# A change to a kernel

A Trainium2 kernel in Tile. Each change is traced through the code before it is run; then its result is given, and at the end why.

## The inputs

The reference program's inputs, by name, type and shape:

~~~text
L0_attn_x: float32 [16, 256, 128]
L0_attn_Wq: float32 [128, 128]
L0_attn_Wk: float32 [128, 128]
L0_attn_Wv: float32 [128, 128]
L0_attn_Wo: float32 [128, 128]
L0_ffn_Wr: float32 [8, 128]
L0_ffn_A: float32 [8, 64, 128]
L0_ffn_Bw: float32 [8, 128, 64]
L1_attn_Wq: float32 [128, 128]
L1_attn_Wk: float32 [128, 128]
L1_attn_Wv: float32 [128, 256]
L1_attn_Wg: float32 [128, 256]
L1_attn_Wo: float32 [256, 128]
L1_attn_gn_weight: float32 [64]
L1_ffn_Wqkv: float32 [6, 128, 3072]
L1_ffn_q_scale: float32 [6, 64]
L1_ffn_k_scale: float32 [6, 64]
L1_ffn_Wo: float32 [6, 1024, 128]
L1_ffn_ln_g: float32 [6, 128]
L1_ffn_ln_b: float32 [6, 128]
L1_ffn_W1: float32 [6, 128, 682]
L1_ffn_b1: float32 [6, 682]
L1_ffn_W2: float32 [6, 341, 128]
L1_ffn_b2: float32 [6, 128]
~~~

## The kernel

This version passes the check below. Parts that the changes do not touch are left out, as marked.

~~~python
import math
from contextlib import ExitStack
from functools import partial
import numpy as np
import concourse.bass as bass
import concourse.tile as tile
from concourse import mybir
from concourse._compat import with_exitstack
F32 = mybir.dt.float32
AF = mybir.ActivationFunctionType
ALU = mybir.AluOpType
AX = mybir.AxisListType
P = 128
NSEQ, T, D = 16, 256, 128
NPAIR = NSEQ // 2
# ... lines 16 to 20 left out
DEPTH, H2, D2, WIN = 6, 16, 64, 32
INNER = H2 * D2
FF = int(D * 4 * 2 / 3)
FFC = [(0, 128), (128, 128), (256, FF - 256)]
XW = WIN + T + 1
NVEC = 9
NRING = 8
def _tables():
# ... lines 29 to 33 left out
    qi = i[:, None] % WIN
    col = np.arange(2 * WIN)[None, :]
    band = (col >= qi) & (col <= qi + WIN)
    first = band & ((i[:, None] >= WIN) | (col >= WIN))
    band = np.where(np.stack([first, band], 1), 0.0, NEG)
# ... lines 39 to 50 left out
    for g in gam:
        for kt in range(2):
            rel = np.arange(kt * P, T)[None, :] - (kt * P + i)[:, None]
            rows.append(np.where(rel >= 0, g ** np.maximum(rel, 0), 0.0))
# ... lines 55 to 58 left out
    sc = base[:, None] ** ((t - T // 2) / (WIN // 2))[None, :]
# ... lines 60 to 62 left out
    tabs = np.stack([cos, sin]).transpose(3, 0, 1, 2, 4).reshape(WIN, -1)
    c["rot2"] = np.tile(tabs, (4, 1))
    e = np.arange(WIN)
    head, blk = e // 8, e % 8
    b8 = np.arange(8)
    gather = (i[:, None, None] // WIN == head[None, None, :]) & (blk[None, None, :] == b8[None, :, None])
# ... lines 69 to 72 left out
    before = (e[None, :] < e[:, None]).astype(np.float64).reshape(1, -1)
    c["before"] = np.broadcast_to(before, (P, NE * NE))
    return {k: np.ascontiguousarray(v, dtype=np.float32) for k, v in c.items()}
_EARLY = ["mask0", "rcos", "rsin", "decay", "expand", "before"]
_LATE = ["ident", "band", "gather"]
@with_exitstack
def kernel_body(ctx: ExitStack, tc: tile.TileContext, a: dict, widths: dict, out: bass.AP):
# ... lines 80 to 82 left out
    const = ctx.enter_context(tc.tile_pool(name="const", bufs=1))
    xres = ctx.enter_context(tc.tile_pool(name="xres", bufs=1))
    psum = dict(space=bass.MemoryType.PSUM)
    dram = ctx.enter_context(tc.tile_pool(name="dram", bufs=1, space=bass.MemoryType.DRAM))
    def bank(pool, name):
        return pool.tile([P, 512], F32, tag=pool.name, name=name)
    def load_consts(pool, names, array):
        whole = pool.tile([P, sum(widths[n] for n in names)], F32, name=f"c_{names[0]}")
        nc.scalar.dma_start(out=whole, in_=array)
        got, at = {}, 0
        for n in names:
            got[n] = whole[:, at : at + widths[n]]
            at += widths[n]
        return got
    c = load_consts(const, _LATE, a["late"])
# ... lines 98 to 101 left out
        ps = bank(ps_tr, f"tr_{name}")
# ... lines 103 to 105 left out
    def norm_stats(wk, src, name):
# ... lines 107 to 116 left out
        nc.gpsimd.tensor_tensor(nb, mv[:, :, 0], rs, ALU.mult)
        nc.gpsimd.tensor_scalar(nb, nb, -1.0, None, ALU.mult)
        return rs, nb
    def norm_apply(wk, src, rs, nb, name):
        kind = name[0] if name[0] == "a" else int(name[1:]) % 2
        z = wk.tile([P, 4, D], F32, tag=f"ln_z{kind}", bufs=1, name=f"z_{name}")
        for k in range(4):
            nc.scalar.activation(z[:, k, :], src[:, k, :], AF.Identity, bias=nb[:, k : k + 1], scale=rs[:, k : k + 1])
        return z
    class Pair:
        def __init__(self, g):
            self.g, self.pe, self.on = g, {}, None
        def prepare(self, w, wk):
# ... lines 130 to 141 stand in the diff
                nat = wk.tile([P, 512], F32, tag=f"a_{name}", bufs=1, name=f"nat_{name}{g}")
                nc.scalar.mul(nat, ps, scale)
                to = headed[name][g % 2]
                nc.sync.dma_start(out=to, in_=nat)
# ... lines 146 to 152 stand in the diff
            for k in range(4):
                nc.tensor.matmul(
                    ps[:, k * P : (k + 1) * P], lhsT=zT[:, k * P : (k + 1) * P], rhs=w["wv"], start=True, stop=True
                )
            self.vals = w["vals"]
            nc.scalar.copy(
                self.vals.rearrange("t k h d -> t (k h) d")[:, :, 0:D0], ps.rearrange("t (n d) -> t n d", d=D0)
            )
        def scores(self, s, ch):
            g, qT, kT = self.g, self.qT, self.kT
            self.ps = ps_s.tile([P, 4, 512], F32, tag="s", name=f"sa{g}_{s}{ch}")
            for tt in range(2):
                q0 = s * T + tt * P
                for r in range(4):
                    rows = slice(32 * r, 32 * r + 32)
                    nc.tensor.matmul(
                        self.ps[:, r, P : 3 * P] if tt else self.ps[:, r, 0:P],
                        lhsT=qT[rows, ch, q0 : q0 + P],
                        rhs=kT[rows, ch, s * T : s * T + (tt + 1) * P],
                        start=True,
                        stop=True,
                    )
# ... lines 175 to 181 stand in the diff
                    in1=w["mask0"][:, cols],
                    scale=-1.0,
                    scalar=-NEG,
                    op0=ALU.add,
                    op1=ALU.min,
                    accum_out=w["less"][s][:, tt, ch, r, D0 : D0 + 1],
                )
        def turn(self, w, s, ch):
            self.mt = bank(ps_tr, f"mt{self.g}_{s}{ch}")
            for tt in range(2):
# ... lines 192 to 228 left out
        def outputs(self, wk, s, ch):
# ... lines 230 to 233 left out
            pe = [self.pe.pop((s, ch, half)) for half in range(2)]
            for kt in range(2):
                for r in range(4):
                    e = pe[r // 2][:, :, r % 2, :]
                    nc.tensor.matmul(
                        ps[32 * r : 32 * r + 32, kt * P : T],
                        lhsT=self.vals[:, 2 * s + kt, 4 * ch + r, :],
                        rhs=e[:, 2, :] if kt else e[:, 0:2, :],
                        start=(kt == 0),
                        stop=(kt == 1),
                    )
            nc.scalar.copy(self.oT[:, ch, :], ps[:, 0:T])
# ... lines 246 to 252 stand in the diff
                for ch in range(4):
                    nc.tensor.transpose(ps[:, ch * P : (ch + 1) * P], oT[:, ch, tt * P : (tt + 1) * P], ident)
                def over(ps=ps, tt=tt):
                    p3 = ps.rearrange("t (h d) -> t h d", d=32)
                    rec = wk.tile([P, H0, 1], F32, tag="a_rec", name=f"rec{g}_{s}{tt}")
                    nc.vector.reciprocal(rec, p3[:, :, D0 : D0 + 1])
                    nc.vector.tensor_tensor(
                        on[:, 2 * s + tt, :].rearrange("t (h d) -> t h d", h=H0),
                        p3[:, :, 0:D0],
                        rec.to_broadcast([P, H0, D0]),
                        ALU.mult,
                    )
                yield over
        def project(self, w, wk):
# ... lines 267 to 279 stand in the diff
    def mixture(g, w, wk):
# ... lines 281 to 293 stand in the diff
        nc.tensor.matmul(pl[0:2, 0:NE], lhsT=zT[:, 0:512:T], rhs=w["wr"], start=True, stop=True)
        gate = small(NE, "gate")
        lg = small(NE, "lg")
        nc.scalar.copy(lg, pl[0:2, 0:NE])
        def choose():
            mine = lg[:, :, None].to_broadcast([2, NE, NE])
            other = lg[:, None, :].to_broadcast([2, NE, NE])
            gt, eq = small(NE * NE, "gt"), small(NE * NE, "eq")
            gt3 = gt.rearrange("p (e f) -> p e f", e=NE)
            eq3 = eq.rearrange("p (e f) -> p e f", e=NE)
            nc.vector.tensor_tensor(gt3, other, mine, ALU.is_gt)
            nc.vector.tensor_tensor(eq3, other, mine, ALU.is_equal)
            nc.vector.tensor_tensor(eq, eq, w["before"][0:2, :], ALU.mult)
            nc.vector.tensor_tensor(gt, gt, eq, ALU.add)
            rank, chosen = small(NE, "rank"), small(NE, "chosen")
            nc.vector.tensor_reduce(rank, gt3, AX.X, ALU.add)
            nc.vector.tensor_scalar(chosen, rank, TOPK - 0.5, None, ALU.is_lt)
            mx, ex, sm = small(1, "mx"), small(NE, "ex"), small(1, "sm")
            nc.vector.tensor_reduce(mx, lg, AX.X, ALU.max, negate=True)
            nc.scalar.activation(ex, lg, AF.Exp, bias=mx)
            nc.vector.tensor_tensor(ex, ex, chosen, ALU.mult)
# ... lines 315 to 327 stand in the diff
                pe[:, 2 * ch : 2 * ch + 2],
                lhsT=w["expand"][0:NE, ch * P : (ch + 1) * P],
                rhs=gT,
                start=True,
                stop=True,
            )
        gcol = wk.tile([P, 4, 2], F32, tag="m_gcol", name=f"gcol{g}")
        nc.scalar.copy(gcol.rearrange("p c s -> p (c s)"), pe[:, 0:8])
# ... lines 336 to 343 stand in the diff
                nc.tensor.matmul(
                    pm[:, s * P : (s + 1) * P],
                    lhsT=wag[:, s, ch, :],
                    rhs=w["wb"][:, ch, :],
# ... lines 348 to 372 stand in the diff
            for tt in range(2):
                at = s * T + tt * P
                nc.tensor.matmul(
                    ps[:, tt * T : (tt + 1) * T], lhsT=zT[:, at : at + P], rhs=w["wqk"], start=True, stop=True
                )
            t1 = wk.tile([P, 512], F32, tag="r_t1", name=f"t1r{g}_{s}")
            t1s.append(t1)
            def rotate(ps=ps, t1=t1, s=s):
                t2 = wk.tile([P, 512], F32, tag="r_t2", bufs=1, name=f"t2r{g}_{s}")
                nc.vector.tensor_tensor(t1, ps, w["rcos"], ALU.mult)
                half = "p (n s d) -> p n s d"
                nc.vector.tensor_tensor(
                    t2.rearrange(half, s=2, d=DK1 // 2),
                    ps.rearrange(half, s=2, d=DK1 // 2)[:, :, ::-1, :],
                    w["rsin"].rearrange(half, s=2, d=DK1 // 2),
                    ALU.mult,
                )
                nc.gpsimd.tensor_tensor(t1, t1, t2, ALU.add)
            yield rotate
        v = wk.tile([P, 4, 2 * D], F32, tag="r_v", bufs=1, name=f"vr{g}")
        gs = wk.tile([P, 4, 2 * D], F32, tag="r_g", bufs=1, name=f"gr{g}")
        def gated(k):
            ps = bank(ps_tr, f"pvg{g}_{k}")
            nc.tensor.matmul(ps, lhsT=zT[:, k * P : (k + 1) * P], rhs=w["wvg"], start=True, stop=True)
            nc.scalar.activation(gs[:, k, :], ps[:, 2 * D : 4 * D], AF.Tanh, scale=0.5)
            nc.scalar.copy(v[:, k, :], ps[:, 0 : 2 * D])
            return partial(
                nc.vector.scalar_tensor_tensor, gs[:, k, :], gs[:, k, :], 1.0, ps[:, 2 * D : 4 * D], ALU.add, ALU.mult
            )
        qks = []
        for k in range(4):
            yield gated(k)
            if k % 2:
                s = k // 2
                qk = wk.tile([P, 2, 2, P], F32, tag="r_qk", name=f"qk{g}_{s}")
# ... lines 408 to 414 stand in the diff
            for kt in range(2):
                for n in range(2):
                    rows = slice(DK1 * (2 * h2 + n), DK1 * (2 * h2 + n + 1))
                    nc.tensor.matmul(
                        pss[n][:, T : T + P] if kt else pss[n][:, 0:T],
                        lhsT=qks[s][rows, kt, 1, :],
                        rhs=qks[s][rows, 1, 0, :] if kt else qks[s][rows, :, 0, :],
                        start=True,
                        stop=True,
                    )
            def decayed():
                for n in range(2):
                    h = 2 * h2 + n
                    at = wk.tile([P, T + P], F32, tag="r_at", bufs=6, name=f"at{g}_{s}_{h}")
                    nc.vector.tensor_tensor(
                        at, pss[n][:, 0 : T + P], w["decay"][:, h * (T + P) : (h + 1) * (T + P)], ALU.mult
# ... lines 431 to 434 left out
        def weighed(s, tt):
# ... lines 436 to 447 left out
            if tt == 0:
                os_.append(
                    (
                        wk.tile([P, 2, T], F32, tag="r_o", name=f"ro{g}_{s}"),
                        wk.tile([P, 2, T], F32, tag="r_sq", bufs=1, name=f"sq{g}_{s}"),
                    )
                )
            ob, sq = os_[s]
            nc.scalar.activation(sq[:, tt, :], o[:, 0:T], AF.Square)
            nc.scalar.copy(ob[:, tt, :], o[:, 0:T])
            nc.gpsimd.tensor_tensor(ob[:, tt, :], ob[:, tt, :], gs[:, 2 * s + tt, :], ALU.mult)
        def normed(s):
            ob, sq = os_[s]
            ms = wk.tile([P, 8], F32, tag="r_ms", name=f"ms{g}_{s}")
            nc.vector.tensor_reduce(ms, sq.rearrange("p t (n d) -> p (t n) d", d=DV1), AX.X, ALU.add)
            nc.vector.tensor_scalar(ms, ms, 1.0 / DV1, EPS, ALU.mult, ALU.add)
            nc.gpsimd.tensor_tensor(ms, ms, mhalf[:, 0:8], ALU.pow)
            on = wk.tile([P, 4, P], F32, tag="r_on", name=f"onr{g}_{s}")
            nc.gpsimd.tensor_tensor(
                on.rearrange("p a (n d) -> p (a n) d", d=DV1),
                ob.rearrange("p t (n d) -> p (t n) d", d=DV1),
                ms[:, :, None].to_broadcast([P, 8, DV1]),
                ALU.mult,
            )
            ons.append(on)
        oT = wk.tile([P, 2, 512], F32, tag="r_oT", bufs=1, name=f"oTr{g}")
        yield raw(0, 0)
# ... lines 475 to 497 stand in the diff
                nc.tensor.matmul(
                    y[:, k * P : (k + 1) * P],
                    lhsT=oT[:, ch, k * P : (k + 1) * P],
                    rhs=w["wo1"][:, ch, :],
# ... lines 502 to 522 stand in the diff
        nc.gpsimd.memset(xt[:, :, 0 : WIN + 1], 0.0)
        xs.append(xt)
    def xs_halves(g, s):
        return (xs[g][0:64, s, WIN : WIN + T], xs[g][64:128, s, WIN + 1 : WIN + 1 + T])
    scaled = [dram.tile([P, 2, 2, 2, T], F32, name=f"rot{l}") for l in range(DEPTH)]
    def scale_tables(pool):
        qks = pool.tile([P, DEPTH, 2, 2], F32, tag="qks", bufs=1, name="qks")
        nc.scalar.dma_start(out=qks, in_=a["qks"].rearrange("p (l k h) -> p l k h", l=DEPTH, k=2))
        for l in range(DEPTH):
            for k in range(2):
                mine = pool.tile([P, 2, 2, T], F32, tag="rot", bufs=1, name=f"rot_l{l}_{k}")
# ... lines 534 to 536 left out
                for cs in range(2):
                    yield
                    sc = qks[:, l, k, ::-1] if cs else qks[:, l, k, :]
                    nc.gpsimd.tensor_tensor(
                        mine[:, cs], mine[:, cs], sc[:, :, None].to_broadcast([P, 2, T]), ALU.mult
                    )
                nc.sync.dma_start(out=scaled[l][:, :, k], in_=mine)
    kept = [dram.tile([P, 4, D], F32, name=f"kept{g}") for g in range(NPAIR)]
    xn = []
    with ExitStack() as early:
        xp = early.enter_context(tc.tile_pool(name="xp", bufs=1))
        ew = early.enter_context(tc.tile_pool(name="ew", bufs=1))
        for g in range(NPAIR):
            xt = xp.tile([P, 4, D], F32, name=f"xn{g}")
            nc.sync.dma_start(out=xt, in_=x_tok[g])
            xn.append(xt)
        w = load_consts(ew, _EARLY, a["early"])
        for name, shape, src in (
# ... lines 555 to 559 left out
            ("wa", [P, 4, D], a["wa"].rearrange("(c p) h -> p c h", p=P)),
            ("wb", [P, 4, D], a["wb"].rearrange("(c p) h -> p c h", p=P)),
            ("wqk", [P, 2 * P], a["wqk1"]),
            ("wvg", [P, 4 * P], a["wvg1"]),
            ("wo1", [P, 2, D], a["wo1"].rearrange("(c p) n -> p c n", p=P)),
# ... lines 565 to 574 left out
        for n in range(2):
            for kind in ("qT", "kT"):
# ... lines 577 to 583 left out
                w[kind].append(t)
        w["vals"] = ew.tile([P, 4, H0, 32], F32, name="vals")
        nc.gpsimd.memset(w["vals"][:, :, :, D0:], 0.0)
        nc.gpsimd.memset(w["vals"][:, :, :, D0 : D0 + 1], 1.0)
        w["less"] = []
        for n in range(2):
            t = ew.tile([P, 2, 4, 4, 32], F32, name=f"less{n}")
            nc.gpsimd.memset(t, 0.0)
            w["less"].append(t)
        nc.scalar.mul(w["gn"], w["gn"], 0.5)
        ps_s = early.enter_context(tc.tile_pool(name="ps_sa", bufs=1, **psum))
        ps_p = early.enter_context(tc.tile_pool(name="ps_pa", bufs=1, **psum))
        ps_tr = early.enter_context(tc.tile_pool(name="ps_ma", bufs=2, **psum))
# ... lines 597 to 635 stand in the diff
                pairs[0].maxima(w, wk, 0, 0, r)
            for n, (g, s, ch) in enumerate(steps):
                here = pairs[g]
                ahead = steps[n + 1] if n + 1 < len(steps) else None
                behind = steps[n - 1] if n else None
# ... lines 641 to 664 stand in the diff
                between()
                maxima(1)
                flush()
                if behind:
# ... lines 669 to 710 stand in the diff
    ps_tr = ps_m
    vecs = kc.tile([P, DEPTH, NVEC], F32, name="vecs")
    nc.scalar.dma_start(out=vecs, in_=a["vecs"].rearrange("p (l n) -> p l n", l=DEPTH))
    ring = []
    for n in range(NRING):
        t = kc.tile([P, 2, 2, WIN + T], F32, name=f"qk{n}")
        nc.gpsimd.memset(t[:, :, :, 0:WIN], 0.0)
        ring.append(t)
    band = c["band"]
    gather = c["gather"].rearrange("p (b m) -> p b m", b=8)
    vdr = [dram.tile([WIN + T, INNER], F32, name=f"vdr{n}") for n in range(2)]
    ndr = [dram.tile([2, H2, T], F32, name=f"ndr{n}") for n in range(2)]
    for n in range(2):
        nc.gpsimd.memset(ring[n][0:WIN, :, :, :], 0.0)
        nc.sync.dma_start(
            out=vdr[n][0:WIN, :].rearrange("t (k h n) -> t k h n", k=2, h=2), in_=ring[n][0:WIN, :, :, WIN:]
        )
    def load_qk(l, G):
        w = lw.tile([P, 2, 2, P], F32, tag=f"wqk{G}", name=f"wqk{l}_{G}")
        src = a["wqk2"][l].rearrange("d (g k h n) -> d g k h n", g=4, k=2, h=2)
        nc.sync.dma_start(out=w, in_=src[:, G])
        return w
    def load_rot(l):
        rot = lw.tile([P, 2, 2, 2, T], F32, tag="rot", name=f"rot{l}")
        nc.sync.dma_start(out=rot, in_=scaled[l])
        return rot
# ... lines 737 to 740 left out
    def load_o(l):
        w = kc.tile([P, 8, D], F32, tag="wo", name=f"wo{l}")
        nc.sync.dma_start(out=w, in_=a["wo2"][l].rearrange("p (c n) -> p c n", c=8))
        return w
    def load_ff(l):
        w1 = kc.tile([P, 2 * FF], F32, tag="w1", name=f"w1_{l}")
        w2 = kc.tile([P, 3, D], F32, tag="w2", name=f"w2_{l}")
        nc.sync.dma_start(out=w1, in_=a["w1"][l])
        nc.sync.dma_start(out=w2[:, 0:2, :], in_=a["w2"][l, 0:256].rearrange("(c p) n -> p c n", p=P))
        nc.sync.dma_start(out=w2[0 : FF - 256, 2, :], in_=a["w2"][l, 256:FF])
        return w1, w2
    class Unit:
        def __init__(self, u):
            self.u, self.l, self.q = u, u // NSEQ, u % NSEQ
            self.g, self.s = self.q // 2, self.q % 2
            self.qk = [ring[(4 * u + G) % NRING] for G in range(4)]
            self.sqs, self.t2, self.sms, self.pTs = [], [], [], {}
# ... lines 758 to 777 stand in the diff
        def norms(self):
            u = self.u
            nr = bank(ps_m, f"nr{u}")[:, 0:64]
            for b in range(8):
                for hf in range(2):
                    for G in range(4):
                        nc.tensor.matmul(
                            nr[32 * G : 32 * G + 32, :],
                            lhsT=gather[:, b, :],
                            rhs=self.sqs[G][:, :, hf, WIN * b : WIN * b + WIN],
                            start=(b == 0 and hf == 0),
                            stop=(b == 7 and hf == 1),
                        )
            rn = s2.tile([P, 64], F32, tag="rn", name=f"rn{u}")
# ... lines 792 to 795 left out
            nc.sync.dma_start(
                out=nd.rearrange("k h (b t) -> (h b) k t", t=WIN), in_=rn.rearrange("p (k t) -> p k t", k=2)
            )
            self.bc = s2.tile([P, 4, 2, T], F32, tag="bc", bufs=1, name=f"bc{u}")
# ... lines 800 to 805 left out
        def normalise(self, G):
            to = self.qk[G][:, :, :, WIN : WIN + T]
            nc.gpsimd.tensor_tensor(to, to, self.bc[:, G, :, None, :].to_broadcast([P, 2, 2, T]), ALU.mult)
        def values(self, tt):
            u, w = self.u, weights["v"]
            vn = s2.tile([P, 2, 512], F32, tag="vn", name=f"vn{u}_{tt}")
            cols = slice(WIN + tt * P, WIN + (tt + 1) * P)
# ... lines 813 to 817 left out
            nc.sync.dma_start(
                out=vd[WIN + tt * P : WIN + (tt + 1) * P, :], in_=vn.rearrange("t p n -> t (p n)")
            )
            if tt == 1:
                self.v = s2.tile([P, 8, 8, D2], F32, tag="v", name=f"v{u}")
                for p in range(2):
                    src = vd[0:64, p * 512 : (p + 1) * 512]
                    src = bass.AP(src.tensor, src.offset, [[INNER, 64], [WIN * INNER, 8], [1, 512]])
                    nc.sync.dma_start(out=self.v[64 * p : 64 * p + 64].rearrange("c b j d -> c b (j d)"), in_=src)
        def scores(self, hu, tt):
            u, qk = self.u, self.qk
            if tt == 0:
                self.ps = ps_s.tile([P, 2, 2, 2, 2, 2 * WIN], F32, tag="s", name=f"s{u}_{hu}")
            for G in range(4):
                for hf in range(2):
                    for b in range(4):
                        for r2 in range(2):
                            rows = slice(32 * (2 * hu + r2), 32 * (2 * hu + r2) + 32)
                            at = WIN * (4 * tt + b)
                            nc.tensor.matmul(
                                self.ps[32 * b : 32 * b + 32, r2, tt, G // 2, G % 2, :],
                                lhsT=qk[G][rows, 0, hf, WIN + at : 2 * WIN + at],
                                rhs=qk[G][rows, 1, hf, at : at + 2 * WIN],
                                start=(hf == 0),
                                stop=(hf == 1),
                            )
        def shifted(self, hu):
            u = self.u
            sm = s2.tile([P, 2, 2, 2, 2, 2 * WIN], F32, tag="sm", name=f"sm{u}_{hu}")
# ... lines 847 to 853 left out
            mx = s2.tile([P, 16], F32, tag="mx", name=f"mx{u}_{hu}")
            nc.vector.tensor_reduce(mx, s3, AX.X, ALU.max)
            nc.gpsimd.tensor_tensor(s3, s3, mx[:, :, None].to_broadcast([P, 16, 2 * WIN]), ALU.subtract)
            self.sms.append(sm)
# ... lines 858 to 860 left out
        def sums(self, hu):
            if hu == 0:
                self.rec = s2.tile([P, 4, 2, 2, 2], F32, tag="rec", name=f"rec{self.u}")
            su = s2.tile([P, 16], F32, tag="su", name=f"su{self.u}_{hu}")
# ... lines 865 to 870 left out
        def turn(self, hu, tt):
# ... lines 872 to 874 left out
            pT = s2.tile([P, 512], F32, tag="pT", bufs=3, name=f"pT{self.u}_{hu}{tt}")
            nc.scalar.copy(pT, pt)
            self.pTs[hu, tt] = pT
        def outputs(self, hu, tt):
            if hu == 0:
                self.o = ps_o.tile([P, 2, 8, D2], F32, tag="o", name=f"o{self.u}_{tt}")
            pT = self.pTs.pop((hu, tt))
            for j in range(4):
                for b in range(4):
                    for p in range(2):
                        rows = slice(64 * p, 64 * p + 64)
                        at = j * P + WIN * b
                        nc.tensor.matmul(
                            self.o[WIN * b : WIN * b + WIN, p, 4 * hu + j, :],
                            lhsT=pT[rows, at : at + WIN],
# ... lines 890 to 893 left out
        def finish(self, tt):
            self.on = s2.tile([P, 2, 4, P], F32, tag="on", bufs=1, name=f"on{self.u}_{tt}")
            nc.vector.tensor_tensor(
                self.on.rearrange("t p m (e d) -> t (p m e) d", e=2),
# ... lines 898 to 901 left out
                ALU.mult,
            )
        def turn_back(self, tt):
            if tt == 0:
                self.oT = s2.tile([P, 8, T], F32, tag="oT", bufs=1, name=f"oT{self.u}")
            for p in range(2):
                ot = bank(ps_m, f"ot{self.u}_{tt}{p}")
                for m in range(4):
                    nc.tensor.transpose(ot[:, m * P : (m + 1) * P], self.on[:, p, m, :], ident)
# ... lines 911 to 913 left out
        def project_out(self):
            y = bank(ps_m, f"y{self.u}")
            for ch in range(8):
                nc.tensor.matmul(
                    y[:, 0:T], lhsT=weights["o"][:, ch, :], rhs=self.oT[:, ch, :], start=(ch == 0), stop=(ch == 7)
                )
            for hf, dst in enumerate(xs_halves(self.g, self.s)):
                nc.vector.tensor_tensor(dst, dst, y[64 * hf : 64 * hf + 64, 0:T], ALU.add)
    def feed_forward(l, g):
# ... lines 923 to 925 left out
        def first():
            ps = bank(ps_m, f"fn{l}_{g}")
            for k in range(4):
                cols = slice(WIN + (k % 2) * P, WIN + (k % 2 + 1) * P)
                nc.tensor.transpose(ps[:, k * P : (k + 1) * P], xs[g][:, k // 2, cols], ident)
            nat = s2.tile([P, 4, D], F32, tag="f_nat", bufs=1, name=f"nat{l}_{g}")
            nc.scalar.copy(nat.rearrange("p k d -> p (k d)"), ps)
            st = s2.tile([P, 4, 6], F32, tag="ln_st", name=f"st_f{l}_{g}")
            mv = s2.tile([P, 4, 2], F32, tag="ln_mv", name=f"mv_f{l}_{g}")
# ... lines 935 to 937 left out
            rs = s2.tile([P, 4], F32, tag="rs", name=f"rs_f{l}_{g}")
# ... lines 939 to 941 left out
            if last:
                t["res"] = s2.tile([P, 4, D], F32, tag="f_res", bufs=1, name=f"res{g}")
                nc.sync.dma_start(out=t["res"], in_=kept[g])
        def centred():
            nat, mv, rs = t["nat"], t["mv"], t["rs"]
            z = t["z"] = s2.tile([P, 4, D], F32, tag="ln_z", name=f"z_f{l}_{g}")
            for k in range(4):
                nc.vector.tensor_scalar(
                    z[:, k, :], nat[:, k, :], mv[:, k, 0:1], rs[:, k : k + 1], ALU.subtract, ALU.mult
                )
        def second():
            t["zT"] = s2.tile([P, 512], F32, tag="f_zT", bufs=1, name=f"fz{l}_{g}")
# ... lines 954 to 956 left out
            t["h"] = s2.tile([P, 3, 512], F32, tag="f_h", bufs=1, name=f"fh{l}_{g}")
        def gated(n):
            f0, m = FFC[n]
            w1, zT = weights["ff"][0], t["zT"]
            pg = bank(ps_m, f"fg{l}_{g}{n}")
            nc.tensor.matmul(pg[0:m, :], lhsT=w1[:, FF + f0 : FF + f0 + m], rhs=zT, start=True, stop=True)
            gl = s2.tile([P, 512], F32, tag="f_gl", bufs=1, name=f"fgl{l}_{g}{n}")
# ... lines 964 to 966 left out
            nc.vector.scalar_tensor_tensor(
                t["h"][0:m, n, :], pa[0:m, :], vec[0:m, n : n + 1], gl[0:m, :], ALU.add, ALU.mult
            )
        def final():
            y = bank(ps_m, f"fy{l}_{g}")
            for n, (_, m) in enumerate(FFC):
                nc.tensor.matmul(
                    y, lhsT=weights["ff"][1][0:m, n, :], rhs=t["h"][0:m, n, :], start=(n == 0), stop=(n == 2)
                )
            end = s2.tile([P, 2, T], F32, tag="f_nat", bufs=1, name=f"end{g}") if last else None
            for hf in range(2):
                rows = slice(64 * hf, 64 * hf + 64)
                old = xs[g][rows, :, WIN + hf : WIN + hf + T]
# ... lines 980 to 996 left out
        return [first, centred, second, partial(gated, 0), gated_rest, final]
    weights = {}
    units = [Unit(u) for u in range(DEPTH * NSEQ)]
    later = []
    def step(i, of, *args):
        if 0 <= i < len(units):
            getattr(units[i], of)(*args)
    def filler():
        if later:
            later.pop(0)()
    def load(i, what, how, first=0):
        if 0 <= i < len(units) and units[i].q == first:
            weights[what] = how(units[i].l)
    def projected(i, G):
        step(i, "project", G)
        load(i + 1, ("qk", G), partial(load_qk, G=G))
    with tc.manual_schedule():
        for G in range(4):
            load(0, ("qk", G), partial(load_qk, G=G))
        load(0, "rot", load_rot)
        load(0, "v", load_v)
        for i in range(-2, len(units) + 1):
            load(i - 1, "o", load_o)
# ... lines 1020 to 1025 stand in the diff
            load(i + 2, "v", load_v)
# ... lines 1027 to 1035 stand in the diff
            step(i, "turn", 0, 0)
# ... lines 1037 to 1053 stand in the diff
            step(i, "outputs", 1, 0)
            step(i, "finish", 0)
# ... lines 1056 to 1062 stand in the diff
            step(i + 2, "norms")
            step(i + 2, "add", 3)
            filler()
# ... lines 1066 to 1072 stand in the diff
    import concourse.bacc as _bacc
    from concourse.bass_utils import run_bass_kernel_spmd as _run
    f = {k: np.asarray(v) for k, v in inputs.items()}
    consts = _tables()
    widths = {k: v.shape[1] for k, v in consts.items()}
    vecs = np.zeros((P, DEPTH, NVEC), np.float32)
    b1 = f["L1_ffn_b1"]
    for n, (f0, m) in enumerate(FFC):
        vecs[:m, :, n] = b1[:, f0 : f0 + m].T
        vecs[:m, :, 3 + n] = b1[:, FF + f0 : FF + f0 + m].T
    for n, name in ((6, "ln_g"), (7, "ln_b"), (8, "b2")):
        vecs[:, :, n] = f[f"L1_ffn_{name}"].T
    qkv = f["L1_ffn_Wqkv"]
    wqk2 = qkv[:, :, : 2 * INNER].reshape(DEPTH, D, 2, 4, 4, 2, WIN).transpose(0, 1, 3, 2, 5, 4, 6)
    wqk2 = wqk2.reshape(DEPTH, D, 2 * INNER)
    wv2 = qkv[:, :, 2 * INNER :].reshape(DEPTH, D, 2, 2, 4, D2).transpose(0, 1, 3, 4, 2, 5)
    wv2 = wv2.reshape(DEPTH, D, INNER)
    wo2 = f["L1_ffn_Wo"].reshape(DEPTH, 2, 2, 4, D2, D).transpose(0, 1, 4, 2, 3, 5)
    wo2 = wo2.reshape(DEPTH, P, 8 * D)
    qks = np.stack([f["L1_ffn_q_scale"], f["L1_ffn_k_scale"]]).reshape(2, DEPTH, 2, WIN)
    qks = np.tile(qks.transpose(3, 1, 0, 2).reshape(WIN, -1), (4, 1))
    arrays = {
        "x": f["L0_attn_x"],
        "late": np.concatenate([consts[n] for n in _LATE], 1),
# ... lines 1097 to 1102 left out
        "wa": f["L0_ffn_A"].reshape(NE * RANK, D),
        "wb": f["L0_ffn_Bw"].transpose(0, 2, 1).reshape(NE * RANK, D),
# ... lines 1105 to 1120 left out
    for name, v in arrays.items():
        v = np.ascontiguousarray(v)
        sent[f"in_{name}_dram"] = v
        args[name] = nc.dram_tensor(f"in_{name}_dram", v.shape, mybir.dt.from_np(v.dtype), kind="ExternalInput").ap()
    out = nc.dram_tensor("out_0_dram", (NSEQ, T, D), F32, kind="ExternalOutput").ap()
# ... lines 1126 to 1129 left out
~~~

## The check

Each version is built for the chip and then run in the instruction-level simulator with its race detector on. The run must end, and the outputs must be finite and agree with the reference within bounds. A version can fail by a data race, a semaphore race, a deadlock, NaN or inf, wrong values, a read of memory that it has not written, or a refusal by the build. The simulator fills memory that was never written with NaN and refuses most reads of bytes that still belong to an earlier tile. Tile gives a tile its slot at its first write; tiles of one tag take their slots in the order in which the code first writes them, while other ready work may be reordered; a deadlock over slots is found when the kernel is built.

## Change 1, to the kernel above

~~~diff
--- before.py
+++ after.py
@@ -130,12 +130,12 @@
             g, t = self.g, {}
             def stats():
                 t["rs"], t["nb"] = norm_stats(wk, xn[g], f"a{g}")
-            yield stats
+            yield stats, 4
             t["z"] = norm_apply(wk, xn[g], t["rs"], t["nb"], f"a{g}")
-            yield None
+            yield 2
             zT = self.zT = wk.tile([P, 512], F32, tag="a_zT", bufs=1, name=f"zTa{g}")
             nc.scalar.copy(zT, transposed(t["z"], f"a{g}"))
-            yield None
+            yield 1
             for name, dst, scale in (("wq", w["qT"][g % 2], 1.0 / math.sqrt(D0)), ("wk", w["kT"][g % 2], 1.0)):
                 ps = bank(ps_tr, f"pa{name}{g}")
                 nc.tensor.matmul(ps, lhsT=w[name], rhs=zT, start=True, stop=True)
@@ -146,7 +146,7 @@
                 for r in range(4):
                     src = to.rearrange("(c r d) t -> r d c t", r=4, d=D0)[r]
                     nc.sync.dma_start(out=dst[32 * r : 32 * r + D0], in_=src)
-                yield None
+                yield 1
             self.qT, self.kT = w["qT"][g % 2], w["kT"][g % 2]
         def values(self, w):
             ps, zT = bank(ps_tr, f"pav{self.g}"), self.zT
@@ -175,7 +175,7 @@
         def maxima(self, w, wk, s, ch, r):
             for tt in range(2):
                 cols = slice(P, 3 * P) if tt else slice(0, P)
-                junk = wk.tile([P, 2 * P], F32, tag="a_junk", name=f"junk{self.g}_{s}{ch}{r}{tt}")
+                junk = wk.tile([P, 2 * P], F32, tag="a_junk", bufs=1, name=f"junk{self.g}_{s}{ch}{r}{tt}")
                 nc.vector.tensor_tensor_reduce(
                     out=junk[:, 0 : (tt + 1) * P],
                     in0=self.ps[:, r, cols],
@@ -246,7 +246,7 @@
         def divide(self, wk, s):
             g, oT = self.g, self.oT
             if s == 0:
-                self.on = wk.tile([P, 4, D], F32, tag="a_on", bufs=1, name=f"on{g}")
+                self.on = wk.tile([P, 4, D], F32, tag="a_on", bufs=2, name=f"on{g}")
             on = self.on
             for tt in range(2):
                 ps = bank(ps_tr, f"ta{g}_{s}{tt}")
@@ -267,13 +267,13 @@
             g = self.g
             onT = wk.tile([P, 512], F32, tag="a_onT", bufs=1, name=f"onTa{g}")
             nc.scalar.copy(onT, transposed(self.on, f"oa{g}"))
-            yield None
+            yield 1
             y = bank(ps_tr, f"ya{g}")
             for k in range(4):
                 nc.tensor.matmul(
                     y[:, k * P : (k + 1) * P], lhsT=onT[:, k * P : (k + 1) * P], rhs=w["wo"], start=True, stop=True
                 )
-            yield partial(add_to, g, y)
+            yield partial(add_to, g, y), 2
     def add_to(g, y):
         xf = xn[g].rearrange("p k d -> p (k d)")
         nc.vector.tensor_tensor(xf, xf, y, ALU.add)
@@ -281,13 +281,13 @@
         t = {}
         def stats():
             t["rs"], t["nb"] = norm_stats(wk, xn[g], f"m{g}")
-        yield stats
+        yield stats, 4
         z = norm_apply(wk, xn[g], t["rs"], t["nb"], f"m{g}")
-        yield None
+        yield 2
         zT = wk.tile([P, 512], F32, tag="m_zT", bufs=1, name=f"zTm{g}")
         nc.scalar.copy(zT, transposed(z, f"m{g}"))
         nc.gpsimd.tensor_tensor(xn[g], xn[g], z, ALU.add)
-        yield None
+        yield 1
         def small(n, tag):
             return wk.tile([2, n], F32, tag=f"m_{tag}", name=f"{tag}{g}")
         pl = bank(ps_tr, f"pl{g}")
@@ -315,13 +315,12 @@
             nc.vector.tensor_reduce(sm, ex, AX.X, ALU.add)
             nc.vector.reciprocal(sm, sm)
             nc.vector.tensor_scalar(gate, ex, sm, None, ALU.mult)
-        yield choose
-        yield None
+        yield choose, 5
         pg = bank(ps_tr, f"pg{g}")
         nc.tensor.matmul(pg[0:NE, 0:2], lhsT=gate, rhs=ident[0:2, 0:2], start=True, stop=True)
         gT = wk.tile([NE, 2], F32, tag="m_gT", name=f"gT{g}")
         nc.scalar.copy(gT, pg[0:NE, 0:2])
-        yield None
+        yield 1
         pe = bank(ps_tr, f"pe{g}")
         for ch in range(4):
             nc.tensor.matmul(
@@ -336,8 +335,7 @@
         wag = wk.tile([P, 2, 4, D], F32, tag="m_wag", bufs=1, name=f"wag{g}")
         for s in range(2):
             nc.gpsimd.tensor_tensor(wag[:, s], w["wa"], gcol[:, :, s : s + 1].to_broadcast([P, 4, D]), ALU.mult)
-        yield None
-        yield None
+        yield 3
         pm = bank(ps_tr, f"pm{g}")
         for s in range(2):
             for ch in range(4):
@@ -348,25 +346,25 @@
                     start=(ch == 0),
                     stop=(ch == 3),
                 )
-        mix = wk.tile([P, 2, P], F32, tag="m_mix", name=f"mix{g}")
+        mix = wk.tile([P, 2, P], F32, tag="m_mix", bufs=1, name=f"mix{g}")
         nc.scalar.copy(mix.rearrange("p s n -> p (s n)"), pm[:, 0 : 2 * P])
-        yield None
+        yield 1
         y = bank(ps_tr, f"ym{g}")
         for k in range(4):
             nc.tensor.matmul(
                 y[:, k * P : (k + 1) * P], lhsT=zT[:, k * P : (k + 1) * P], rhs=mix[:, k // 2, :], start=True, stop=True
             )
-        yield partial(add_to, g, y)
+        yield partial(add_to, g, y), 2
     def retention(g, w, wk):
         t = {}
         def stats():
             t["rs"], t["nb"] = norm_stats(wk, xn[g], f"r{g}")
-        yield stats
+        yield stats, 4
         z = norm_apply(wk, xn[g], t["rs"], t["nb"], f"r{g}")
-        yield None
+        yield 2
         zT = wk.tile([P, 512], F32, tag="r_zT", bufs=1, name=f"zTr{g}")
         nc.scalar.copy(zT, transposed(z, f"r{g}"))
-        yield None
+        yield 1
         t1s = []
         for s in range(2):
             ps = bank(ps_tr, f"pqk{g}_{s}")
@@ -408,7 +406,7 @@
                 tr = transposed(t1s[s].rearrange("p (k d) -> p k d", k=4), f"qk{g}_{s}")
                 nc.scalar.copy(qk.rearrange("p t k n -> p (t k n)"), tr)
                 qks.append(qk)
-                yield None
+                yield 1
         attn = {}
         def raw(s, h2):
             pss = [bank(ps_tr, f"sr{g}_{s}_{h}") for h in (2 * h2, 2 * h2 + 1)]
@@ -475,23 +473,22 @@
         yield raw(0, 1)
         yield raw(1, 0)
         weighed(0, 0)
-        yield None
+        yield 1
         weighed(0, 1)
         yield partial(normed, 0)
         yield raw(1, 1)
         weighed(1, 0)
-        yield None
+        yield 1
         weighed(1, 1)
-        yield partial(normed, 1)
+        yield partial(normed, 1), 2
         for s in range(2):
-            yield None
             tr = transposed(ons[s], f"onr{g}_{s}")
             nc.scalar.mul(
                 oT[:, :, s * T : (s + 1) * T].rearrange("p c (t n) -> p t c n", t=2),
                 tr.rearrange("p (t c n) -> p t c n", t=2, c=2),
                 w["gn"],
             )
-        yield None
+            yield 2
         y = bank(ps_tr, f"yr{g}")
         for k in range(4):
             for ch in range(2):
@@ -502,21 +499,21 @@
                     start=(ch == 0),
                     stop=(ch == 1),
                 )
-        yield partial(add_to, g, y)
+        yield partial(add_to, g, y), 2
     def enter_stack(g, wk):
         nc.sync.dma_start(out=kept[g], in_=xn[g])
         t = {}
         def stats():
             t["rs"], t["nb"] = norm_stats(wk, xn[g], f"s{g}")
-        yield stats
+        yield stats, 4
         z = norm_apply(wk, xn[g], t["rs"], t["nb"], f"s{g}")
-        yield None
+        yield 2
         ps = transposed(z, f"s{g}")
         for s in range(2):
             lo, hi = xs_halves(g, s)
             nc.scalar.copy(lo, ps[0:64, s * T : (s + 1) * T])
             nc.scalar.copy(hi, ps[64:128, s * T : (s + 1) * T])
-        yield None
+        yield 1
     xs = []
     for g in range(NPAIR):
         xt = xres.tile([P, 2, XW], F32, name=f"xs{g}")
@@ -597,39 +594,44 @@
         wk = early.enter_context(tc.tile_pool(name="wk", bufs=2))
         pairs = [Pair(g) for g in range(NPAIR)]
         steps = [(g, s, ch) for g in range(NPAIR) for s in range(2) for ch in range(4)]
-        late = []
-        before, after = [], []
-        live = []
-        def item(queue):
-            while queue:
-                try:
-                    got = next(queue[0])
-                except StopIteration:
-                    queue.pop(0)
-                    continue
-                if got is not None:
-                    late.append(got)
-                return True
-            return False
+        late, live = [], []
+        class Chain:
+            def __init__(self, *parts):
+                self.parts, self.ready = list(parts), 0
+            def item(self, ahead=None):
+                while self.parts and not (ahead and len(ahead.parts) >= len(self.parts)):
+                    try:
+                        got = next(self.parts[0])
+                    except StopIteration:
+                        self.parts.pop(0)
+                        continue
+                    post, gap = got if isinstance(got, tuple) else (None, got) if isinstance(got, int) else (got, 1)
+                    if post:
+                        late.append(post)
+                    self.ready = place[0] + gap
+                    return True
+                return False
+        place = [0]
         def flush():
             while late:
                 late.pop(0)()
         def chain(g):
-            yield from pairs[g].project(w, wk)
-            yield from mixture(g, w, wk)
-            yield from retention(g, w, wk)
-            yield from enter_stack(g, wk)
-        def between():
-            for _ in range(len(live)):
-                q = live.pop(0)
-                if item(q):
-                    live.append(q)
+            return Chain(pairs[g].project(w, wk), mixture(g, w, wk), retention(g, w, wk), enter_stack(g, wk))
+        def between(first=()):
+            place[0] += 1
+            live[:] = [c for c in live if c.parts]
+            for c in first:
+                if c.ready <= place[0] and c.item():
+                    return
+            for n, c in enumerate(live):
+                if c.ready <= place[0] and c.item(live[n - 1] if n else None):
                     return
         tables = scale_tables(wk)
         with tc.manual_schedule():
             next(tables)
-            before.append(pairs[0].prepare(w, wk))
-            while item(before):
+            before = Chain(pairs[0].prepare(w, wk))
+            after = Chain()
+            while before.item():
                 flush()
             pairs[0].scores(0, 0)
             for r in range(4):
@@ -641,24 +643,18 @@
                 def maxima(r):
                     if ahead:
                         pairs[ahead[0]].maxima(w, wk, ahead[1], ahead[2], r)
-                if (s, ch) == (0, 0):
-                    while item(before):
+                if (s, ch) == (0, 0) and g + 1 < NPAIR:
+                    before = Chain(pairs[g + 1].prepare(w, wk))
+                if (s, ch) == (0, 2) and g > 0:
+                    live.append(chain(g - 1))
+                if (s, ch) == (1, 3):
+                    while before.item():
                         flush()
-                    if g + 1 < NPAIR:
-                        before.append(pairs[g + 1].prepare(w, wk))
-                if (s, ch) == (0, 2) and len(live) > 1:
-                    while item(live[0]):
-                        flush()
-                    live.pop(0)
-                if (s, ch) == (0, 2) and g > 0:
-                    live.append([chain(g - 1)])
                 here.turn(w, s, ch)
-                item(before)
-                flush()
                 here.shift(wk, s, ch)
                 if ahead:
                     pairs[ahead[0]].scores(ahead[1], ahead[2])
-                between()
+                between([before])
                 maxima(0)
                 here.probabilities(wk, s, ch, 0)
                 flush()
@@ -669,42 +665,35 @@
                     pairs[behind[0]].outputs(wk, behind[1], behind[2])
                 if (s, ch) == (0, 0):
                     here.values(w)
-                if behind:
-                    if behind[2] == 3:
-                        after.append(pairs[behind[0]].divide(wk, behind[1]))
+                if behind and behind[2] == 3:
+                    after = Chain(pairs[behind[0]].divide(wk, behind[1]))
                 flush()
                 maxima(2)
-                if not item(before):
-                    between()
+                between([before])
                 here.probabilities(wk, s, ch, 1)
                 flush()
                 maxima(3)
                 between()
                 flush()
                 next(tables, None)
-                if after:
-                    item(after)
-                else:
-                    between()
+                between([after])
                 flush()
                 between()
                 flush()
             pairs[NPAIR - 1].outputs(wk, 1, 3)
-            after.append(pairs[NPAIR - 1].divide(wk, 1))
-            while item(after):
+            after = Chain(pairs[NPAIR - 1].divide(wk, 1))
+            while after.item():
                 flush()
             for _ in tables:
                 pass
-            live.append([chain(NPAIR - 1)])
+            live.append(chain(NPAIR - 1))
             while live:
-                for q in live[:1] + live:
-                    item(q)
-                    flush()
-                live = [q for q in live if q]
+                between()
+                flush()
     lw = ctx.enter_context(tc.tile_pool(name="lw", bufs=1))
     kc = ctx.enter_context(tc.tile_pool(name="kc", bufs=1))
     s2 = ctx.enter_context(tc.tile_pool(name="s2", bufs=2))
-    ps_qk = ctx.enter_context(tc.tile_pool(name="ps_qk", bufs=1, **psum))
+    ps_qk = ctx.enter_context(tc.tile_pool(name="ps_qk", bufs=2, **psum))
     ps_s = ctx.enter_context(tc.tile_pool(name="ps_sc", bufs=1, **psum))
     ps_o = ctx.enter_context(tc.tile_pool(name="ps_ob", bufs=1, **psum))
     ps_m = ctx.enter_context(tc.tile_pool(name="ps_m", bufs=2, **psum))
@@ -758,20 +747,17 @@
         def project(self, G):
             u, w, rot = self.u, weights["qk", G], weights["rot"]
             xq = xs[self.g][:, self.s, WIN : WIN + T]
-            ps = ps_qk.tile([P, 2, 2, T], F32, tag="qk", name=f"pqk{u}_{G}")
+            sq = s2.tile([P, 2, 2, T], F32, tag="sq", bufs=4, name=f"sq{u}_{G}")
+            t2 = s2.tile([P, 2, 2, T], F32, tag="t2", name=f"t2_{u}_{G}")
             for k in range(2):
+                ps = ps_qk.tile([P, 2, T], F32, tag="qk", name=f"pqk{u}_{G}{k}")
                 for hf in range(2):
-                    nc.tensor.matmul(ps[:, k, hf, :], lhsT=w[:, k, hf, :], rhs=xq, start=True, stop=True)
-            sq = s2.tile([P, 2, 2, T], F32, tag="sq", bufs=4, name=f"sq{u}_{G}")
-            nc.scalar.activation(sq, ps, AF.Square)
+                    nc.tensor.matmul(ps[:, hf, :], lhsT=w[:, k, hf, :], rhs=xq, start=True, stop=True)
+                nc.scalar.activation(sq[:, k], ps, AF.Square)
+                nc.vector.tensor_tensor(t2[:, k], ps[:, ::-1, :], rot[:, 1, k], ALU.mult)
+                nc.vector.tensor_tensor(self.qk[G][:, k, :, WIN : WIN + T], ps, rot[:, 0, k], ALU.mult)
             self.sqs.append(sq)
-            t2 = s2.tile([P, 2, 2, T], F32, tag="t2", name=f"t2_{u}_{G}")
-            nc.vector.tensor_tensor(t2, ps[:, :, ::-1, :], rot[:, 1], ALU.mult)
             self.t2.append(t2)
-            self.ps_qk = ps
-        def rotate(self, G):
-            to = self.qk[G][:, :, :, WIN : WIN + T]
-            nc.vector.tensor_tensor(to, self.ps_qk, weights["rot"][:, 0], ALU.mult)
         def add(self, G):
             to = self.qk[G][:, :, :, WIN : WIN + T]
             nc.gpsimd.tensor_tensor(to, to, self.t2[G], ALU.add)
@@ -1020,6 +1006,7 @@
             load(i, "ff", load_ff, first=3)
             step(i, "scores", 0, 0)
             step(i + 1, "values", 0)
+            step(i - 1, "turn_back", 1)
             step(i, "scores", 0, 1)
             step(i, "shifted", 0)
             step(i + 1, "values", 1)
@@ -1027,9 +1014,11 @@
             step(i, "scores", 1, 0)
             step(i, "exponentials", 0)
             step(i + 1, "normalise", 0)
+            step(i - 1, "project_out")
+            if i >= 1 and units[i - 1].s == 1:
+                later += feed_forward(units[i - 1].l, units[i - 1].g)
+            step(i, "scores", 1, 1)
             projected(i + 2, 0)
-            step(i, "scores", 1, 1)
-            step(i + 2, "rotate", 0)
             step(i + 2, "add", 0)
             step(i, "shifted", 1)
             step(i + 1, "normalise", 1)
@@ -1037,17 +1026,12 @@
             step(i, "turn", 0, 1)
             filler()
             projected(i + 2, 1)
-            step(i + 2, "rotate", 1)
             step(i, "exponentials", 1)
             step(i, "outputs", 0, 0)
-            step(i - 1, "project_out")
-            if i >= 1 and units[i - 1].s == 1:
-                later += feed_forward(units[i - 1].l, units[i - 1].g)
             step(i, "sums", 0)
             step(i + 2, "add", 1)
             step(i + 1, "normalise", 2)
             projected(i + 2, 2)
-            step(i + 2, "rotate", 2)
             step(i, "turn", 1, 0)
             step(i, "turn", 1, 1)
             step(i, "sums", 1)
@@ -1056,7 +1040,6 @@
             step(i + 2, "add", 2)
             step(i + 1, "normalise", 3)
             projected(i + 2, 3)
-            step(i + 2, "rotate", 3)
             load(i + 3, "rot", load_rot)
             step(i, "outputs", 0, 1)
             step(i, "turn_back", 0)
@@ -1066,7 +1049,6 @@
             step(i, "outputs", 1, 1)
             step(i, "finish", 1)
             filler()
-            step(i, "turn_back", 1)
         while later:
             filler()
 def kernel(**inputs):
~~~

### Trace

1. Hunks in order.
- `prepare`: yields become gaps (`stats, 4`, `2`, `1`, `1`).
- `maxima`: `a_junk` goes to bufs=1. `divide`: `a_on` goes to bufs=2.
- `project`, `mixture`, `retention`, `enter_stack`: yields carry gaps; `m_mix` goes to bufs=1.
- Driver: class `Chain`, counter `place`, a new `between`; the drain of `before` moves, and the one of `live` at (0, 2) is removed.
- `ps_qk`: bufs=2.
- `Unit.project`: one bank-sized tile per k, and it now writes `self.qk[G]`; `rotate` is removed.
- Main loop: `turn_back(1)` and `project_out` of unit i-1 move, `scores(1,1)` goes ahead of `projected(i+2,0)`, and the feed-forward append moves up.

2. Space. `a_on` gains 4·128·4 = 2048 bytes, `a_junk` loses 1024 and `m_mix` loses 1024: net zero. In PSUM, `ps_qk` was one tile of 2·2·256·4 = 4096 bytes (2 banks). It is now two tiles of 2048 bytes (2 banks). `ps_s` takes 2, `ps_o` 2 and `ps_m` 2, so 8 in all, which is the eight banks the Trainium skill's PSUM page gives.

3. `Chain.item` parsing. A tuple gives (post, gap), an int gives (None, gap), and anything else gives (got, 1). `raw` and `gated` yield callables. `place` is defined after the class but before any call. `late` and `live` are no longer rebound (`live[:] =`). The `c` in `between` is local, so `c["band"]` later still finds the dict. `Chain()` with no parts returns False.

4. Does a post run before its chain resumes? Every gap is at least 1, and a `flush()` stands between each two calls of `between`: P1 flushes after `probabilities(...,0)`, P2 after `maxima(1)`, P3 after `probabilities(...,1)`, and P4 to P6 directly. So `t["rs"]`, `gate` and `ons` exist when read.

5. `prepare(g+1)` against pair g. Each step has six places, with `before` offered at P1 and P3. With pair g starting at place 48g, its items fall at 48g+1 (stats), +7, +9 (`a_zT`), +13 and +15. `values(g)` reads the old `zT` in step (0,0), before +9, so the single `a_zT` slot is free. At +19 StopIteration sets `self.qT`; the drain at (1,3) also guarantees it before `scores` of the next pair. `w["qT"][(g+1)%2]` was last read by pair g-1, which finished its scores earlier.

6. `divide`. `after` is created at the ch 0 step and runs at P5 of that step and of the next, the former cadence. Its second half ends in step (g,0,1); `chain(g-1)` is appended at (g,0,2). The reads of `on` therefore follow its writes.

7. Can the chains pile up so that a slot waits for a later instruction? A chain has 2+8+22+3 = 35 items. A pair has 48 places, of which `before` takes 5 and `after` 4, leaving 39. Hand run from the start of pair 1 (t=1): chain 0 has p1 at 14, p2 at 16, mixture stats at 18, mixture end at 36, retention stats at 38, `normed(1)` at 67, retention end at 73, stack stats at 75 and its last item at 81. Chain 1, appended at 61, has p1 at 68, mixture stats at 72 and apply at 76.
Middle: chain 3, appended at 157, has p1 at 176 and stats at 181, while chain 2 ends at 190. Chain 4 has p1 at 226 and chain 5 at 279. Before the tail, two chains at most are live.

8. `on{g}` is first written at relative place 29 of pair g, sometimes before chain g-1's `project` (not at t=77 against 68 for pair 2, nor at 125 against 121, but then 173 against 176). One slot could be asked for too early; with two, the needed release is of `on{g-2}`, whose read lies about a pair earlier. `on7` at t=317 needs chain 5's p1 at 279. Closed by `bufs=2`.

9. Bufs=1 tags shared by two chains, among them: `m_zT`, `m_wag`, `m_mix`, `r_v`, `r_oT`. The test `len(ahead.parts) >= len(self.parts)` stops a chain from entering a part before its predecessor has left it, and leaving happens only at StopIteration, after the last post. `ln_z{kind}` goes by parity, so only chains g and g+2 could collide. The end has three: chain 5 in its stack part (stats 335, apply 339, end 341), chain 6 in mixture and chain 7 in project. Chain 7 cannot start its mixture until chain 6 leaves its own, long after 341. No overlap.

10. Norm statistics. The tags in `norm_stats` are left out. If they have the pool's two slots, three sets open at once would matter. The sets open together are pairs, among them: chain 1 stats 72 to 76 with chain 0 stats 75 to 79; 127 to 133 with 128 to 132; `prepare` 145 to 151 with retention 150 to 154; 283 to 287 with 286 to 290, where pair 7 starts no `prepare`. In the tail, chain 6 (332 to 336) overlaps chain 5 (335 to 339). Never three.

11. `ps_tr` with two banks. `raw` holds both until `decayed` is flushed. The P1 and P3 places before `probabilities` already hosted chain items; the body of `probabilities` is left out, and nothing printed adds a bank allocation there. The removed `item(before)` between `turn` and `shift` lowers the pressure on `mt`.

12. `Unit.project`. `ps[:, ::-1, :]`, `rot[:, 1, k]`, `t2[:, k]` and `self.qk[G][:, k, :, WIN:...]` are all [P,2,T]; each Vector op has one PSUM input, and narrow PSUM writes do not arise. Two `start=True` matmuls on disjoint columns of one bank accumulate nothing, and the PSUM page says clearing bits leaves data.
Does it overwrite a ring tile in use? NRING=8, so unit i+2 has unit i's slots: (4(i+2)+G)%8 = (4i+G)%8. The last reader, `scores(i,1,1)`, now stands before `projected(i+2, 0)`, and the other G come later. `add(G)` follows its `project(G)`. Closed.

13. `turn_back(i-1,1)` reads `on` from `finish(1)` of the previous trip; the next `finish(0)` is later in this trip. It fills `oT` before `project_out(i-1)`, and `turn_back(i,0)` reallocates `oT` after that. `load(i-1,"o")` comes first. The range ends at i = len(units), which covers the last unit.

14. Feed-forward. There are three fillers per trip and six items, so each list drains in two trips. Pair 0's list begins at q=2: `first`, `centred`, `second`; then `gated(0)` at q=3, after `load(i,"ff",first=3)`. Pair 7's list ends at q=1 of the next layer, before w1 is replaced. Part of `second` is left out, but its printed work is `f_zT` and the allocation of `f_h`; w1 is read in `gated`. Both `project_out` calls of the pair precede `first`.

15. Weighing. No fault was found. The riskiest new access is the write of `self.qk[G]` inside `project`, closed by `step(i, "scores", 1, 1)` standing ahead of `projected(i + 2, 0)`. Next come the chains' slots, closed by the parts test and `bufs=2` on `a_on`. What remains uncertain is bank use in the unprinted `probabilities`. The forecast is a pass.

Verdict before the run: it passes the check (chance of passing: 88 in 100).

### Result

The version passed the check. It also gave the right result on a Trainium2 chip.

## Why change 1 passed

A near version deadlocked:

~~~text
DeadlockException: Deadlock detected!
Tile on4_3735 (needed by I-3743, InstTensorTensor from kernel.py::259) is waiting for a slot of tag 'a_on' of pool 'wk' (bufs=1); all of that tag's slots are held by on3_2914.
Tile or2_11_3772 (needed by I-3773, InstMatmult from kernel.py::439) is waiting for a slot of tag 'ps_ma' of pool 'ps_ma' (bufs=2); all of that tag's slots are held by mt4_11_3758, ta4_00_3736.
If the tiles on a line above must be live at the same time, raise bufs= for their tag or give some of them another tag.
  line 1108, in kernel: with tile.TileContext(nc) as tc:
~~~

From that version to this one:

~~~diff
--- before.py
+++ after.py
@@ -176,5 +176,5 @@
             for tt in range(2):
                 cols = slice(P, 3 * P) if tt else slice(0, P)
-                junk = wk.tile([P, 2 * P], F32, tag="a_junk", name=f"junk{self.g}_{s}{ch}{r}{tt}")
+                junk = wk.tile([P, 2 * P], F32, tag="a_junk", bufs=1, name=f"junk{self.g}_{s}{ch}{r}{tt}")
                 nc.vector.tensor_tensor_reduce(
                     out=junk[:, 0 : (tt + 1) * P],
@@ -247,5 +247,5 @@
             g, oT = self.g, self.oT
             if s == 0:
-                self.on = wk.tile([P, 4, D], F32, tag="a_on", bufs=1, name=f"on{g}")
+                self.on = wk.tile([P, 4, D], F32, tag="a_on", bufs=2, name=f"on{g}")
             on = self.on
             for tt in range(2):
@@ -347,5 +347,5 @@
                     stop=(ch == 3),
                 )
-        mix = wk.tile([P, 2, P], F32, tag="m_mix", name=f"mix{g}")
+        mix = wk.tile([P, 2, P], F32, tag="m_mix", bufs=1, name=f"mix{g}")
         nc.scalar.copy(mix.rearrange("p s n -> p (s n)"), pm[:, 0 : 2 * P])
         yield 1
~~~

The weakest place is the output tile of `divide`. `self.on` is first written at s == 0 of pair g, while its predecessor's tile is released only after `transposed(self.on, f"oa{g}")` in that pair's `project`, a chain item whose place the new driver decides. Taking t=1 as pair 1's first place, on{g} is first written at t=48(g-1)+29. By the trace's count that is 77 against chain 1's read at 68 and 125 against 121, both in time. For pair 4 it is 173 against chain 3's read at 176: the write comes first in program order.

With `bufs=1` that is a cycle, and the message names exactly this pair: on4 waits for the slot held by on3. Its second line closes the cycle: `ta4_00` cannot be released while on4's write waits, `mt4_11` holds the other bank, and or2_11 gets none, while the read of on3 needs a bank of the same tag and stands after or2_11 in the code. By the same count t=175 is the first place of step (4,1,1), just after its `turn`, where chain 2's or2_11 would fall.

`bufs=2` makes on4 need on2, read at 121. The rule, from the message and the check's text: tiles of one tag take slots in order of first writes, and a write placed before the read that frees its only slot can deadlock the build, as it does here where the read needs a bank that the waiting write keeps held.

The trace in hindsight. The forecast was right. Step 8 decided it: its "173 against 176" is the first crossing, and the message's on4 and on3 are that pair. Recounted: a chain's 35 items, 39 free places, chain 0's run from 14 to 81, and on7 at 317. The conclusions held, but some places in the hand run are false. Step 7 puts chain 5's p1 at 279, and step 8 repeats it: chain 5 is appended at 253, chain 4 takes its retention stats at 254 and is not ready again until 258, `before` takes 255, and the parts test does not hold chain 5 back, so its p1 falls at 256 and its mixture stats at 259. The later places in steps 9 and 10 shift with it: chain 5 ends at 334, before chain 7 is appended, so the end does not have three chains live as step 9 says. The slack for on7 only grows, and no three sets of statistics are open at once in the recount either. Steps 10, 11 and 14 rested partly on left-out lines (`norm_stats`, `probabilities`, `second`); the pass in the simulator and the right result on the chip settle those doubts for this version. Step 11 treated the two `ps_tr` banks apart from `a_on`, while the near run shows them stuck in the same cycle.

To carry over. When a new driver lets chain items lag behind the main steps, count for every pair the place of each tile's first write against the place of the read that frees its slot; here the first two pairs checked were in time and pair 4 was not.
